# A change to a kernel

A Trainium2 kernel in raw Bass. Each change is traced through the code before it is run; then its result is given, and at the end why.

## The inputs

From the reference program:

~~~python
kernel_name = 'mk_macaron_d1_jaxref_r8_800db0'
~~~

The reference program's inputs, by name, type and shape:

~~~text
L0_attn_x: float32 [1, 2048, 128]
L0_attn_Wq: float32 [128, 128]
L0_attn_Wk: float32 [128, 128]
L0_attn_Wv: float32 [128, 128]
L0_attn_Wo: float32 [128, 128]
L0_attn_gn_weight: float32 [128]
L0_attn_gn_bias: float32 [128]
L0_ffn_Wqkv: float32 [6, 128, 3072]
L0_ffn_q_scale: float32 [6, 64]
L0_ffn_k_scale: float32 [6, 64]
L0_ffn_Wo: float32 [6, 1024, 128]
L0_ffn_ln_g: float32 [6, 128]
L0_ffn_ln_b: float32 [6, 128]
L0_ffn_W1: float32 [6, 128, 682]
L0_ffn_b1: float32 [6, 682]
L0_ffn_W2: float32 [6, 341, 128]
L0_ffn_b2: float32 [6, 128]
~~~

## The kernel

This version passes the check below. Parts that the changes do not touch are left out, as marked.

~~~python
import concourse.bass as bass
from concourse import mybir
from contextlib import ExitStack
P = 128
NTOK = 2048
DEPTH = 6
HEADS, DHEAD = 16, 64
INNER = HEADS * DHEAD
WIN = 32
CH = INNER // P
GT = 512
NG = NTOK // GT
TPL = NTOK // P
TILES = DEPTH * TPL
GROUPS = DEPTH * NG
HID = 341
HCH = [(0, 128), (128, 128), (256, HID - 256)]
KW = WIN + GT
RH = 8
RD = P // RH
AHEAD = 12
LAST = TILES + 8
def by_tile(per, n, it, add=0):
    v = per * n + add
    return v if it is None else it * (TPL * per) + v
def by_group(per, n, it, add=0):
    v = per * n + add
    return v if it is None else it * (NG * per) + v
def by_layer(per, n, it, add=0):
    v = per * n + add
    return v if it is None else it * per + v
def need(engine, sem, value):
    if not isinstance(value, int) or value > 0:
        engine.wait_ge(sem, value)
def after(engine, sem, per, m, k, it, s):
    if it is None and m >= (s + 1) * TILES:
        m, k = (s + 1) * TILES - 1, per - 1
    need(engine, sem, by_tile(per, m, it, k + 1))
def build_macaron(nc, x, w_qk, w_vt, w_out, q_rows, w1, w2, prm_ffn, w_ret, gn, tables, consts, mask_n, ident,
                  dec_a, dec_v, m_dram, out):
# ... lines 41 to 44 left out
    with ctx:
        def sb(name, shape, dt=fp32):
            return ctx.enter_context(nc.sbuf_tensor(name, shape, dt))
        def sem(name):
            return ctx.enter_context(nc.semaphore(name))
        QA = ctx.enter_context(nc.psum_tensor("QA", [P, 2, 512], fp32))
        VS = ctx.enter_context(nc.psum_tensor("VS", [P, 2, 512], fp32))
        TB = ctx.enter_context(nc.psum_tensor("TB", [P, 2, 512], fp32))
        FB = ctx.enter_context(nc.psum_tensor("FB", [P, 2, 512], fp32))
        X = sb("X", [P, NTOK])
# ... lines 55 to 61 stand in the diff
        PRF = sb("PRF", [P, 9])
        PRB = sb("PRB", [P, 7])
        QROW = sb("QROW", [P, 4 * DHEAD])
        TAB = sb("TAB", [P, 4, 4 * DHEAD])
# ... lines 66 to 68 left out
        QN = sb("QN", [P, 2, 4, 512])
        QT = sb("QT", [P, 2, CH, P])
        KT = sb("KT", [P, CH, KW])
        Z = sb("Z", [P, 2, 2 * GT])
        PT = sb("PT", [P, 2, CH, P])
# ... lines 74 to 86 left out
        MX = sb("MX", [P, 2, 2, CH])
        SM = sb("SM", [P, 2, 2, CH])
        RC = sb("RC", [P, 2, 2, CH])
        MASKN = sb("MASKN", [P, 2, 2, WIN], bf16)
# ... lines 91 to 93 left out
        LNB = sb("LNB", [P, 1])
        RST = sb("RST", [P, 24])
        BNS = sb("BNS", [P, 24])
        GN = sb("GN", [P, 3])
# ... lines 98 to 104 stand in the diff
        DV = KTF[:, 0:10 * P].rearrange("p (a n) -> p a n", n=P)
        DA = KTF[:, 1280:2304].rearrange("p (a n) -> p a n", n=P)
        RWT = KTF[:, 2304:2816].rearrange("p (a n) -> p a n", n=P)
        BLK = KTF[:, 2816:3072].rearrange("p (a n) -> p a n", n=P)
        B16, BDG = BLK[:, 0, :], BLK[:, 1, :]
        QNF = QN[:, :, :, :].rearrange("p a b n -> p (a b n)")
        QR, KR = QNF[:, 0:NTOK], QNF[:, NTOK:2 * NTOK]
        QD = QT[:, :, :, :].rearrange("p a b n -> p (a b n)")
        KD = Z[:, :, :].rearrange("p a n -> p (a n)").rearrange("p (a n) -> p a n", n=P)
        KV = V4[:, 0:2, :, :].rearrange("p a b n -> p (a b n)").rearrange("p (a n) -> p a n", n=2 * P)
        QM = V4[:, 2, :, :].rearrange("p (i b) (a n) -> p i (b a) n", i=2, n=P)
        AM = V4[:, 3, :, :].rearrange("p (i b) n -> p i b n", i=2)
# ... lines 117 to 129 stand in the diff
            sem(n) for n in ("s_qk", "s_vp", "s_st", "s_tt", "s_tt3", "s_pt", "s_o", "s_ot"))
        s_cen, s_var, s_up, s_dn, s_bv = sem("s_cen"), sem("s_var"), sem("s_up"), sem("s_dn"), sem("s_bv")
        s_t12, s_red, s_rm, s_nw, s_r = sem("s_t12"), sem("s_red"), sem("s_rm"), sem("s_nw"), sem("s_r")
        s_mx, s_z, s_sum, s_rc, s_res = sem("s_mx"), sem("s_z"), sem("s_sum"), sem("s_rc"), sem("s_res")
        s_xn, s_h, s_y, s_prb, s_w1 = sem("s_xn"), sem("s_h"), sem("s_y"), sem("s_prb"), sem("s_w1")
        s_sq, s_ve, s_te, s_te3, s_pe, s_ex, s_oe = (
            sem(n) for n in ("s_sq", "s_ve", "s_te", "s_te3", "s_pe", "s_ex", "s_oe"))
        s_rl, s_re, s_fsq, s_fl, s_frs, s_ge = (sem(n) for n in
                                                ("s_rl", "s_re", "s_fsq", "s_fl", "s_frs", "s_ge"))
        s_ts, s_add, s_qn, s_pn, s_kp = sem("s_ts"), sem("s_add"), sem("s_qn"), sem("s_pn"), sem("s_kp")
        s_rq, s_rqe, s_rkv, s_rkve, s_rqd, s_rkd = (sem(n) for n in
                                                    ("s_rq", "s_rqe", "s_rkv", "s_rkve", "s_rqd", "s_rkd"))
        s_qm, s_ra, s_am, s_ry, s_ru, s_rss, s_rsb = (sem(n) for n in
                                                      ("s_qm", "s_ra", "s_am", "s_ry", "s_ru", "s_rss", "s_rsb"))
        s_yn, s_yt, s_rtr = sem("s_yn"), sem("s_yt"), sem("s_rtr")
        s_gs1, s_gs1p, s_gs2, s_gs2p, s_gs4, s_gs5, s_gs6 = (sem(n) for n in
                                                            ("s_gs1", "s_gs1p", "s_gs2", "s_gs2p", "s_gs4",
                                                             "s_gs5", "s_gs6"))
        s_gy, s_ro, s_rox, s_fin_ps, s_fin = sem("s_gy"), sem("s_ro"), sem("s_rox"), sem("s_fin_ps"), sem("s_fin")
        s_bns = sem("s_bns")
        s_out_done, s_dchain, s_achain = sem("s_out_done"), sem("s_dchain"), sem("s_achain")
        block = ctx.enter_context(nc.Block())
        def pa(g):
            return QA[:, g, :] if g < 2 else VS[:, g - 2, :]
        def pb(g):
            return TB[:, g, :] if g < 2 else FB[:, g - 2, :]
# ... lines 156 to 159 left out
        HALVES = ((slice(0, 64), 0), (slice(64, 128), 1))
        def live(c, lag, it):
            return it is not None or 0 <= c - lag < TILES
        def group_of(c, first, it):
# ... lines 164 to 169 stand in the diff
        @block.sync
        def _(sp):
            sp.dma_start(XNAT, x[0].rearrange("(t p) c -> p t c", p=P)).then_inc(s_x_in, 16)
            sp.dma_start(CST[:, :, :], consts[:, 0:3, :]).then_inc(s_c_in, 16)
# ... lines 174 to 187 stand in the diff
            def up_weights(at):
                sp.dma_start(W1R[:, :], w1[at].rearrange("a p n -> (a p) n")).then_inc(s_wf, 16)
                sp.dma_start(PRF[:, :], prm_ffn[at].rearrange("a p n -> (a p) n")).then_inc(s_wf, 16)
            def q_rows_in(at):
# ... lines 192 to 200 stand in the diff
            def slot(c, it, s):
                n = s * TILES + c
# ... lines 203 to 208 stand in the diff
                nxt = slice(l, l + 1)
                if c % TPL == AHEAD:
                    sp.wait_ge(s_w1, by_layer(1, s * DEPTH + l - 1, it, 1))
                    sp.wait_ge(s_prb, by_layer(1, s * DEPTH + l - 1, it, 1))
                    up_weights(nxt)
                if c % TPL == TPL - 1:
                    sp.wait_ge(s_ts, by_tile(1, n, it, 1))
                    q_rows_in(nxt)
# ... lines 217 to 225 stand in the diff
            def stack(s):
                if s:
                    sp.wait_ge(s_y, NG + GROUPS)
                first = slice(0, 1)
                q_rows_in(first)
                for c in range(3):
                    table(c)
# ... lines 233 to 250 stand in the diff
            sp.wait_ge(s_z, TILES)
            sp.wait_ge(s_kp, TILES // 4)
            sp.dma_start(RWT, w_ret).then_inc(s_ret_in, 16)
            sp.dma_start(BLK, consts[:, 3:5, :]).then_inc(s_ret_in, 16)
            sp.dma_start(DA, dec_a).then_inc(s_ret_in, 16)
            sp.dma_start(DV, dec_v).then_inc(s_ret_in, 16)
            stack(1)
            sp.wait_ge(s_fin, 4)
            sp.dma_start(out[0].rearrange("(t p) c -> p t c", p=P), XNAT).then_inc(s_out_done, 16)
            sp.wait_ge(s_out_done, 16)
        @block.gpsimd
        def _(po):
            po.sem_inc(s_y, NG)
            po.memset(V4[:, 3, :, :], 0.0).then_inc(s_cst, 1)
            po.memset(EPS[:, :], 1e-5).then_inc(s_cst, 1)
            po.memset(ONE[:, 0:1], 0.0).then_inc(s_cst, 1)
            po.memset(ONE[:, 1:2], 1.0).then_inc(s_cst, 1)
            po.memset(LNB[:, :], 8.0 * 0.6931471805599453).then_inc(s_cst, 1)
            def slot(c, it, s):
                n = s * TILES + c
                def table():
                    po.wait_ge(s_tab[c % 4], by_group(16, (s * TILES + c) // 4, it, 16))
                    if c % TPL == 0:
                        po.wait_ge(s_qr, by_layer(16, n // TPL, it, 16))
                    po.tensor_tensor(TAB[:, c % 4, :], TAB[:, c % 4, :], QROW[:, :], ALU.mult).then_inc(s_ts, 1)
                def rot_add(k):
                    po.wait_ge(s_t12, by_tile(4, n, it, k + 1))
                    if k < 3:
                        after(po, s_tt, 3, n - 2, k, it, s)
                    else:
                        after(po, s_tt3, 1, n - 2, 0, it, s)
                    po.tensor_tensor(QN[:, n % 2, k, :], T1[:, k, :], T2[:, k, :], ALU.add).then_inc(s_add, 1)
                def norm_mult(lag, k):
                    m = n - lag
                    if k == 0:
                        po.wait_ge(s_r, by_tile(1, m, it, 1))
                    po.wait_ge(s_add, by_tile(4, m, it, k + 1))
                    po.tensor_tensor(heads(QN[:, m % 2, k, :]), heads(QN[:, m % 2, k, :]),
                                     RR[:, m % 2, 8 * k:8 * k + 8].unsqueeze(2).to_broadcast([P, 8, DHEAD]),
                                     ALU.mult).then_inc(s_qn, 1)
                def softmax_mult():
                    m = n - 3
                    po.wait_ge(s_rc, by_tile(1, m, it, 1))
                    for e in range(2):
                        pv = Z[:, m % 2, e * GT:(e + 1) * GT].rearrange("p (a c k) -> p a c k", a=2, c=CH)
                        po.tensor_tensor(pv, pv, RC[:, m % 2, e, :].unsqueeze(1).unsqueeze(3)
                                         .to_broadcast([P, 2, CH, WIN]), ALU.mult).then_inc(s_pn, 1)
                def last_keys():
                    m = n - 2
                    po.wait_ge(s_te3, by_tile(1, m, it, 1))
                    after(po, s_st, 1, m - 3, 0, it, s)
                    more = 0 if m % TPL == TPL - 1 else 1
                    po.tensor_tensor(KT[:, :, 0:WIN], KT[:, :, GT:GT + WIN],
                                     ONE[:, more:more + 1].unsqueeze(1).to_broadcast([P, CH, WIN]), ALU.mult)\
# ... lines 305 to 320 left out
                    rot_add(2)
                if live(c, 1, it):
                    norm_mult(1, 3)
                if live(c, 0, it):
# ... lines 325 to 335 stand in the diff
            stack(0)
            po.wait_ge(s_ret_in, 64)
            for n in range(TPL):
                if n % 4 == 0:
                    po.wait_ge(s_rqe, 2 * (n // 4 + 1))
                if n >= 2:
                    po.wait_ge(s_ra, n - 1)
                po.tensor_tensor(QM[:, n % 2, :, :], QR[:, n * P:(n + 1) * P].unsqueeze(1).to_broadcast([P, RH, P]), HM,
                                 ALU.mult).then_inc(s_qm, 1)
            stack(1)
        def ln_pe(pe, n):
            for k in range(NG + 1):
                if k < NG:
                    nc.tensor.matmul(pa(k), AVG, xg(k), start=True, stop=True).then_inc(s_lmu, 1)
                if k >= 1:
                    g = k - 1
                    pe.wait_ge(s_lsq, n * NG + g + 1)
                    nc.tensor.matmul(pb(g), AVG, T1[:, g, :], start=True, stop=True).then_inc(s_lvar, 1)
        def ln_act(ac, n):
            for k in range(NG + 1):
# ... lines 356 to 358 left out
                if k >= 1:
                    g = k - 1
                    ac.wait_ge(s_lvar, n * NG + g + 1)
                    nc.scalar.activation(T1[:, g, :], pb(g), ACT.Ln, bias=EPS[:, 0:1]).then_inc(s_lln, 1)
                    ac.wait_ge(s_lln, n * NG + g + 1)
                    nc.scalar.activation(T1[:, g, :], T1[:, g, :], ACT.Exp, scale=-0.5).then_inc(s_lrs, 1)
        def ln_dve(ve, n, shifted):
            for g in range(NG):
                ve.wait_ge(s_lmu, n * NG + g + 1)
                nc.vector.tensor_tensor(T2[:, g, :], xg(g), pa(g), ALU.subtract).then_inc(s_lxc, 1)
            for g in range(NG):
                ve.wait_ge(s_lrs, n * NG + g + 1)
                for rows, one in HALVES:
                    a = g * GT + (one if shifted else 0)
                    nc.vector.tensor_tensor(Y[rows, a:a + GT], T2[rows, g, :], T1[rows, g, :], ALU.mult)\
                        .then_inc(s_lnd, 1)
        @block.scalar
        def _(ac):
            def slot(c, it, s):
                n = s * TILES + c
                cen_g, up0_g, up1_g, up2_g = (group_of(c, first, it) for first in (8, 9, 10, 11))
# ... lines 380 to 383 left out
                def qk_out(lag, k):
# ... lines 385 to 393 left out
                    dst = QT[:, m % 2, lo:lo + 4, :] if k % 2 == 0 else \
                        KT[:, lo:lo + 4, WIN + j * P:WIN + (j + 1) * P]
                    nc.scalar.activation(dst, src, ACT.Copy).then_inc(s_te if k < 3 else s_te3, 1)
                def v_out(w):
                    m = n - 4
                    ac.wait_ge(s_vp, by_tile(4, m, it, w + 1))
                    after(ac, s_o, 1, m - 3, 0, it, s)
                    nc.scalar.activation(V4[:, m % 4, w, :], VS[:, w % 2, :], ACT.Copy).then_inc(s_ve, 1)
                def p_out(lag, i):
# ... lines 403 to 405 left out
                    nc.scalar.activation(PT[:, m % 2, 4 * i:4 * i + 4, :],
                                         TB[:, 0, :].rearrange("p (a n) -> p a n", n=P), ACT.Copy).then_inc(s_pe, 1)
                def gelu(g, m):
                    w = HCH[m][1]
                    ac.wait_ge(s_up, by_group(3, s * GROUPS + g, it, m + 1))
                    if m == 0 and g % NG == 0:
                        ac.wait_ge(s_prb, by_layer(1, s * DEPTH + g // NG, it, 1))
                    nc.scalar.activation(GE[0:w, :], FB[0:w, 0, :], ACT.Gelu, bias=PRB[0:w, 2 * m + 1:2 * m + 2])\
                        .then_inc(s_ge, 1)
                if up2_g is not None:
                    gelu(up2_g, 2)
                    ac.preload_act_table_set("natural_log_exp_and_others")
                if up0_g is not None:
                    ac.wait_ge(s_var, by_group(1, s * GROUPS + up0_g, it, 1))
                    nc.scalar.activation(RS[:, :], FB[:, 1, :], ACT.Ln, bias=EPS[:, 0:1]).then_inc(s_fl, 1)
                    ac.wait_ge(s_fl, by_group(1, s * GROUPS + up0_g, it, 1))
                    nc.scalar.activation(RS[:, :], RS[:, :], ACT.Exp, scale=-0.5).then_inc(s_frs, 1)
                if live(c, 5, it):
                    m = n - 5
                    ac.wait_ge(s_o, by_tile(1, m, it, 1))
                    nc.scalar.activation(ON[:, m % 2, :], TB[:, 1, 0:P], ACT.Copy).then_inc(s_oe, 1)
# ... lines 427 to 452 left out
                if cen_g is not None:
                    ac.wait_ge(s_cen, by_group(1, s * GROUPS + cen_g, it, 1))
                    nc.scalar.activation(SQF[:, :], FB[:, 0, :], ACT.Square).then_inc(s_fsq, 1)
                if up0_g is not None:
                    gelu(up0_g, 0)
                    ac.preload_act_table_set("natural_log_exp_and_others")
                if up1_g is not None:
                    gelu(up1_g, 1)
                    ac.preload_act_table_set("natural_log_exp_and_others")
# ... lines 462 to 471 left out
                if (c - 7) % TPL == 0 and (it is not None or c < TILES):
                    l = (c - 7) // TPL
                    ac.wait_ge(s_wf, by_layer(32, s * DEPTH + l, it, 32))
                    need(ac, s_up, by_group(3, s * GROUPS + l * NG, it))
                    nc.scalar.activation(W1[:, :], W1R[:, :], ACT.Copy, scale=PRF[:, 0:1]).then_inc(s_w1, 1)
# ... lines 477 to 494 stand in the diff
                ac.wait_ge(s_rq, r + 1)
                nc.scalar.activation(QR[:, r * GT:(r + 1) * GT], qk[:, 0, :], ACT.Copy).then_inc(s_rqe, 1)
                nc.scalar.activation(KR[:, r * GT:(r + 1) * GT], qk[:, 1, :], ACT.Copy).then_inc(s_rqe, 1)
                ac.wait_ge(s_rkv, r + 1)
                nc.scalar.activation(KV[:, 4 * r:4 * r + 4, :].rearrange("p (b a) n -> p b (a n)", b=2), kv[:, :, :],
                                     ACT.Copy).then_inc(s_rkve, 1)
            for n in range(TPL):
                ac.wait_ge(s_ry, n + 1)
                nc.scalar.activation(YN[:, n % 2, :], (FB[:, 0, 0:P] if n % 2 == 0 else QA[:, 1, 0:P]), ACT.Copy)\
                    .then_inc(s_yn, 1)
                ac.wait_ge(s_rtr, n + 1)
                nc.scalar.activation(Y2[:, n * P:(n + 1) * P], QA[:, 0, 0:P], ACT.Copy).then_inc(s_yt, 1)
# ... lines 507 to 516 left out
        def _(ve):
            def slot(c, it, s):
                n = s * TILES + c
                cen_g, up0_g, up1_g, up2_g = (group_of(c, first, it) for first in (8, 9, 10, 11))
# ... lines 521 to 553 left out
                def attn_residual(rows, one):
                    m = n - 4
                    a = (m % TPL) * P + one
                    return nc.vector.tensor_tensor(Y2[rows, a:a + P], TB[rows, 1, 0:P], Y[rows, a:a + P], ALU.add)
                def hidden(g, m):
                    w = HCH[m][1]
                    ve.wait_ge(s_ge, by_group(3, s * GROUPS + g, it, m + 1))
                    if m == 0 and g % NG == 0:
                        ve.wait_ge(s_prb, by_layer(1, s * DEPTH + g // NG, it, 1))
                    nc.vector.scalar_tensor_tensor(out=HB[0:w, m, :], in0=FB[0:w, 1, :],
                                                   scalar=PRB[0:w, 2 * m:2 * m + 1], in1=GE[0:w, :],
                                                   op0=ALU.add, op1=ALU.mult).then_inc(s_h, 1)
                if up2_g is not None:
                    hidden(up2_g, 2)
# ... lines 568 to 573 stand in the diff
                    m = n - 3
                    ve.wait_ge(s_ex, by_tile(1, m, it, 1))
                    for e in range(2):
                        nc.vector.tensor_reduce(SM[:, m % 2, e, :], Z[:, m % 2, e * GT:(e + 1) * GT].rearrange(
                            "p (a c k) -> p c a k", a=2, c=CH), AX.XY, ALU.add).then_inc(s_sum, 1)
# ... lines 579 to 584 left out
                    square_sum(3)
                    ve.wait_ge(s_red, by_tile(4, n, it, 4))
                    nc.vector.tensor_scalar_max(NRM[:, n % 2, :], SSQ[:, n % 2, :], 1e-24).then_inc(s_rm, 1)
                if up1_g is not None:
                    hidden(up1_g, 1)
                if live(c, 0, it):
                    rotate(3)
                if live(c, 2, it):
                    m = n - 2
                    ve.wait_ge(s_st, by_tile(1, m, it, 1))
                    after(ve, s_pt, 2, m - 2, 1, it, s)
                    for e in range(2):
                        nc.vector.tensor_reduce(MX[:, m % 2, e, :], VS[:, e, :].rearrange(
                            "p (a c k) -> p c a k", a=2, c=CH), AX.XY, ALU.max).then_inc(s_mx, 1)
                    for e in range(2):
                        ve.wait_ge(s_mx, by_tile(2, m, it, e + 1))
                        ins = nc.vector.tensor_tensor(
                            Z[:, m % 2, e * GT:(e + 1) * GT].rearrange("p (a c k) -> p a c k", a=2, c=CH),
                            VS[:, e, :].rearrange("p (a c k) -> p a c k", a=2, c=CH),
                            MX[:, m % 2, e, :].unsqueeze(1).unsqueeze(3).to_broadcast([P, 2, CH, WIN]), ALU.subtract)
# ... lines 605 to 607 left out
                if up2_g is not None:
                    g = up2_g % NG
                    ve.wait_ge(s_dn, by_group(1, s * GROUPS + up2_g, it, 1))
                    after(ve, s_vp, 4, s * TILES + 4 * up2_g + 4, 3, it, s)
                    for rows, one in HALVES:
                        a = g * GT + one
                        ins = nc.vector.scalar_tensor_tensor(out=Y[rows, a:a + GT], in0=FB[rows, 1, :],
                                                             scalar=PRB[rows, 6:7], in1=Y2[rows, a:a + GT],
                                                             op0=ALU.add, op1=ALU.add)
                    ins.then_inc(s_y, 1)
                if (c - 7) % TPL == 0 and (it is not None or c < TILES):
                    l = (c - 7) // TPL
                    ve.wait_ge(s_y, by_group(1, s * GROUPS + l * NG, it, NG))
                    ve.wait_ge(s_bv, by_layer(1, s * DEPTH + l, it, 1))
                    nc.vector.tensor_tensor(PRB[:, 0:4], FB[:, 0, 0:4], PRF[:, 2:6], ALU.add)
                    nc.vector.tensor_tensor(PRB[0:HCH[2][1], 4:6], FB[0:HCH[2][1], 0, 4:6], PRF[0:HCH[2][1], 6:8],
                                            ALU.add)
                    nc.vector.tensor_copy(PRB[:, 6:7], PRF[:, 8:9]).then_inc(s_prb, 1)
                if cen_g is not None:
                    ve.wait_ge(s_frs, by_group(1, s * GROUPS + cen_g, it, 1))
                    nc.vector.tensor_tensor(XN[:, :], FB[:, 0, :], RS[:, :], ALU.mult).then_inc(s_xn, 1)
# ... lines 629 to 634 left out
            def stack(s):
                ln_dve(ve, 2 * s, True)
                all_slots(ve, slot, s)
                ve.wait_ge(s_y, NG + (s + 1) * GROUPS)
                for g in range(NG):
                    for rows, one in HALVES:
                        a = g * GT + one
                        nc.vector.scalar_tensor_tensor(out=X[rows, g * GT:(g + 1) * GT], in0=Y[rows, a:a + GT],
                                                       scalar=0.5, in1=X[rows, g * GT:(g + 1) * GT],
                                                       op0=ALU.mult, op1=ALU.add).then_inc(s_xs, 1)
            def pads():
                nc.vector.memset(Y[64:128, 0:1], 0.0)
                nc.vector.memset(Y2[64:128, 0:1], 0.0)
            ve.wait_ge(s_cst, 5)
            pads()
# ... lines 650 to 663 stand in the diff
            nc.vector.memset(PTF[:, 0:2, :], 0.0).then_inc(s_rss, 1)
            ve.wait_ge(s_ret_in, 64)
            ve.wait_ge(s_gn_in, 16)
            for r in range(NG):
# ... lines 668 to 679 left out
            def decayed(n):
# ... lines 681 to 683 left out
                bank = TB if n % 2 == 0 else VS
                nc.vector.tensor_tensor(AM[:, n % 2, :, :], bank[:, :, :], DA.rearrange("p (b a) n -> p b (a n)", b=2),
                                        ALU.mult).then_inc(s_am, 1)
            decayed(0)
            for n in range(TPL):
                ve.wait_ge(s_ru, n + 1)
                ve.wait_ge(s_rss, n + 1)
                nc.vector.scalar_tensor_tensor(out=RSS, in0=RSS, scalar=GN[:, 2:3], in1=FB[:, 1, 0:P],
# ... lines 692 to 696 left out
                if n + 1 < TPL:
# ... lines 698 to 702 left out
            ve.wait_ge(s_yt, TPL)
# ... lines 704 to 717 left out
            for g in range(NG):
                ve.wait_ge(s_ro, g + 1)
                nc.vector.tensor_tensor(xg(g), xg(g), pa(g), ALU.add).then_inc(s_rox, 1)
# ... lines 721 to 724 left out
            for b in range(4):
                nc.vector.tensor_copy(XNAT.rearrange("p (a b) c -> p a (b c)", a=4)[:, b, :], pa(b))\
                    .then_inc(s_fin, 1)
        @block.tensor
        def _(pe):
            mm = nc.tensor.matmul
            def slot(c, it, s):
                n = s * TILES + c
                cen_g, up0_g, up1_g, up2_g = (group_of(c, first, it) for first in (8, 9, 10, 11))
                edge = c < AHEAD or c >= AHEAD + TILES - TPL
                def project_qk(k):
                    j = c % TPL
                    if k == 0 and j % 4 == 0 and (it is not None or c >= TPL):
                        pe.wait_ge(s_y, by_group(1, (n // TPL - 1) * NG + j // 4, it, NG + 1))
                    if j == 0:
                        pe.wait_ge(s_wq[k], by_layer(16, n // TPL, it, 16))
                    need(pe, s_t12, by_tile(4, n, it, k - 1))
                    mm(QA[:, k % 2, :], Y[:, j * P:(j + 1) * P], WQ[:, k, :], start=True, stop=True).then_inc(s_qk, 1)
                def attend():
# ... lines 744 to 749 left out
                    for b in range(CH):
                        e, prev, cq = b // 4, (b // 2) % 2 == 0, b % 2
                        hq = 2 * e + cq
                        for w in range(4):
                            if not prev:
                                v = V4[:, m % 4, w, hq * P:(hq + 1) * P]
                            elif w:
                                v = V4[:, m % 4, w - 1, hq * P:(hq + 1) * P]
                            else:
                                v = V4[:, (m - 1) % 4, 3, hq * P:(hq + 1) * P]
                            last = mm(TB[32 * w:32 * w + 32, 1, 0:P], PT[:, m % 2, b, 32 * w:32 * w + 32], v,
                                      start=(b == 0), stop=(b == CH - 1), tile_position=(0, 32 * w),
                                      skip_group_check=True)
                    last.then_inc(s_o, 1)
# ... lines 764 to 767 left out
                def p_transpose(lag, i):
# ... lines 769 to 780 left out
                    for b in range(4):
                        last = nc.tensor.transpose(TB[:, 0, b * P:(b + 1) * P],
                                                   Z[:, m % 2, (4 * i + b) * P:(4 * i + b + 1) * P], IDF)
                    last.then_inc(s_pt, 1)
# ... lines 785 to 792 stand in the diff
                        after(pe, s_z, 1, n - 3, 0, it, s)
                    else:
# ... lines 795 to 801 stand in the diff
                    m = n - lag
                    pe.wait_ge(s_qn, by_tile(4, m, it, k + 1))
                    if k == 0:
                        if edge:
# ... lines 806 to 808 left out
                    elif k == 1:
# ... lines 810 to 812 left out
                    elif k == 2:
# ... lines 814 to 819 left out
                    for b in range(4):
                        last = nc.tensor.transpose(TB[:, (0, 1, 1, 0)[k], b * P:(b + 1) * P],
                                                   QN[:, m % 2, k, b * P:(b + 1) * P], IDF)
                    last.then_inc(s_tt if k < 3 else s_tt3, 1)
                def mask_scores():
# ... lines 825 to 828 left out
                    for e in range(2):
                        mm(VS[:, e, :].rearrange("p (a c k) -> p a c k", a=2, c=CH), IDB[:, :],
                           MASKN[:, 0 if m % TPL == 0 else 1, :, :].unsqueeze(2).to_broadcast([P, 2, CH, WIN]),
                           start=True, stop=False, skip_group_check=True)
                def scores():
                    m = n - 2
                    j = m % 4
                    if j == 0 and m % TILES:
                        pe.wait_ge(s_kp, by_tile(1, m // 4, None) if it is None else it * 4 + m // 4)
                    pe.wait_ge(s_te3, by_tile(1, m, it, 1))
                    for ch in range(CH):
                        for e in range(2):
                            r = slice(64 * e, 64 * e + 64)
                            bank = VS[:, e, :].rearrange("p (a c k) -> p a c k", a=2, c=CH)
                            for w in range(4):
                                a = j * P + w * WIN
                                last = mm(bank[32 * w:32 * w + 32, :, ch, :], QT[r, m % 2, ch, w * WIN:(w + 1) * WIN],
                                          KT[r, ch, a:a + 2 * WIN].rearrange("p (a k) -> p a k", a=2), start=False,
                                          stop=(ch == CH - 1), tile_position=(64 * e, 32 * w), skip_group_check=True)
                    last.then_inc(s_st, 1)
                def ffn_centre():
# ... lines 850 to 855 stand in the diff
                def ffn_variance():
                    pe.wait_ge(s_y, by_group(1, s * GROUPS + cen_g, it, NG))
                    pe.wait_ge(s_fsq, by_group(1, s * GROUPS + cen_g, it, 1))
                    mm(FB[:, 1, :], AVG, SQF[:, :], start=True, stop=True).then_inc(s_var, 1)
                def ffn_up(g, m):
                    lo, w = HCH[m]
                    if m == 0:
                        if g % NG == 0:
                            pe.wait_ge(s_w1, by_layer(1, s * DEPTH + g // NG, it, 1))
                        pe.wait_ge(s_xn, by_group(1, s * GROUPS + g, it, 1))
                    else:
                        pe.wait_ge(s_h, by_group(3, s * GROUPS + g, it, m))
                    mm(FB[0:w, 0, :], W1[:, HID + lo:HID + lo + w], XN[:, :], start=True, stop=True)
                    mm(FB[0:w, 1, :], W1[:, lo:lo + w], XN[:, :], start=True, stop=True).then_inc(s_up, 1)
                def ffn_down(m):
                    w = HCH[m][1]
                    if m == 0:
                        if up2_g % NG == 0:
                            pe.wait_ge(s_w2, by_layer(16, s * DEPTH + up2_g // NG, it, 16))
                        pe.wait_ge(s_h, by_group(3, s * GROUPS + up2_g, it, 3))
# ... lines 876 to 881 stand in the diff
                    need(pe, s_ge, by_group(3, s * GROUPS + l * NG, it))
                    for i, (lo, w) in enumerate(HCH):
                        for gate in range(2):
                            at = gate * HID + lo
                            last = mm(FB[0:w, 0, 2 * i + gate:2 * i + gate + 1], W1R[:, at:at + w], PRF[:, 1:2],
                                      start=True, stop=True)
                    last.then_inc(s_bv, 1)
# ... lines 889 to 894 left out
                if live(c, 4, it):
                    p_transpose(4, 1)
                    project_v(0)
# ... lines 898 to 903 stand in the diff
                    qk_transpose(1, 0)
                    qk_transpose(1, 1)
                if live(c, 4, it):
                    project_v(2)
                    project_v(3)
                if live(c, 0, it):
                    project_qk(2)
                if up2_g is not None:
                    ffn_down(0)
                if live(c, 0, it):
                    project_qk(3)
                if up2_g is not None:
                    ffn_down(1)
# ... lines 917 to 920 left out
                if (c - 7) % TPL == 0 and (it is not None or c < TILES):
# ... lines 922 to 941 left out
                all_slots(pe, slot, s)
            pe.wait_ge(s_c_in, 16 * 3)
            pe.wait_ge(s_x_in, 16)
# ... lines 945 to 968 stand in the diff
            pe.wait_ge(s_ret_in, 64)
            pe.wait_ge(s_lnd, 4 * NG)
            pe.wait_ge(s_rss, 1)
            for r in range(NG):
                yr = Y[:, r * GT:(r + 1) * GT]
                qk, kv = (QA, VS) if r % 2 == 0 else (FB, TB)
# ... lines 975 to 977 left out
                mm(qk[:, 0, :], RWT[:, 0, :], yr, start=True, stop=True)
                mm(qk[:, 1, :], RWT[:, 1, :], yr, start=True, stop=True).then_inc(s_rq, 1)
                for c in range(4):
                    last = mm(kv[:, c // 2, (c % 2) * 256:(c % 2) * 256 + 256], yr[:, c * P:(c + 1) * P],
                              RWT[:, 1:3, :], start=True, stop=True)
                last.then_inc(s_rkv, 1)
            def within(n):
# ... lines 985 to 987 left out
                bank = TB if n % 2 == 0 else VS
                for b in range(2):
                    last = mm(bank[:, b, :].rearrange("p (h k) -> p h k", k=P), KR[:, n * P:(n + 1) * P],
                              QM[:, n % 2, 4 * b:4 * b + 4, :], start=True, stop=True)
                last.then_inc(s_ra, 1)
# ... lines 993 to 996 left out
            for n in range(TPL):
# ... lines 998 to 1001 left out
                mm(FB[:, 1, 0:P], KD[:, n, :], KV[:, n, P:2 * P], start=True, stop=True).then_inc(s_ru, 1)
                yb = FB[:, 0, :] if n % 2 == 0 else QA[:, 1, :]
# ... lines 1004 to 1007 left out
                mm(yb[:, 0:P], QD[:, n * P:(n + 1) * P], RSB[:, n % 2, :], start=True, stop=False,
                   skip_group_check=True)
                pe.wait_ge(s_am, n + 1)
                for h in range(RH):
                    last = mm(yb[:, h * RD:(h + 1) * RD], AM[:, n % 2, h // 4, (h % 4) * P:(h % 4 + 1) * P],
                              KV[:, n, P + h * RD:P + (h + 1) * RD], start=False, stop=(h == RH - 1),
                              skip_group_check=True)
                last.then_inc(s_ry, 1)
                if n + 2 < TPL:
# ... lines 1017 to 1022 left out
            mm(TB[:, 0, 0:1], B16, RST[:, 0:1], start=True, stop=True).then_inc(s_gs1p, 1)
            pe.wait_ge(s_gs2, 1)
            mm(TB[:, 1, 0:1], B16, RST[:, 5:6], start=True, stop=True).then_inc(s_gs2p, 1)
            for g in range(NG):
                pe.wait_ge(s_gy, g + 1)
                mm(pa(g), RWT[:, 3, :], Y2[:, g * GT:(g + 1) * GT], start=True, stop=True).then_inc(s_ro, 1)
# ... lines 1029 to 1031 left out
            for t in range(TPL):
                last = nc.tensor.transpose(pa(t // 4)[:, (t % 4) * P:(t % 4 + 1) * P], X[:, t * P:(t + 1) * P], IDF)
            last.then_inc(s_fin_ps, 1)
def shape_constants():
# ... lines 1036 to 1042 left out
    power = (t - NTOK // 2) / f32(WIN // 2)
# ... lines 1044 to 1046 left out
    ch = np.arange(DHEAD)
    d, sign = ch % 32, np.where(ch < 32, -1.0, 1.0)
    tables = np.concatenate([(cos * s64)[:, d], (sin * s64)[:, d] * sign,
                             (cos / s64)[:, d], (sin / s64)[:, d] * sign], axis=1).astype(f32)
    tables = tables.reshape(TPL, P, 4 * DHEAD)
# ... lines 1052 to 1055 left out
    rq = np.arange(P) % WIN
    mask_n = np.zeros((P, 2, 2, WIN), f32)
    mask_n[:, :, 0, :] = np.where(rq[:, None] <= np.arange(WIN)[None, :], 0, big)[:, None, :]
    mask_n[:, :, 1, :] = np.where(rq[:, None] >= np.arange(WIN)[None, :], 0, big)[:, None, :]
    mask_n[0:WIN, 0, 0, :] = big
# ... lines 1061 to 1070 left out
def kernel(**inputs):
# ... lines 1072 to 1080 left out
    half = INNER // 2
    w_qk = np.stack([wqkv[:, :, 0:half], wqkv[:, :, INNER:INNER + half], wqkv[:, :, half:INNER],
                     wqkv[:, :, INNER + half:2 * INNER]], axis=2)
    chunks = lambda v: v.reshape(DEPTH, CH, P, P).transpose(0, 2, 1, 3).reshape(DEPTH, P, CH * P)
    w_vt = chunks(wqkv[:, :, 2 * INNER:].transpose(0, 2, 1))
    w_out = chunks(a["L0_ffn_Wo"])
# ... lines 1087 to 1092 left out
    cols = lambda v: np.concatenate([v, np.zeros((DEPTH, pad), v.dtype)], axis=1).reshape(DEPTH, 3, P).transpose(0, 2, 1)
    prm_ffn = np.concatenate([a["L0_ffn_ln_g"][:, :, None], a["L0_ffn_ln_b"][:, :, None],
                              np.stack([cols(b1[:, :HID]), cols(b1[:, HID:])], axis=3).reshape(DEPTH, P, 6),
# ... lines 1096 to 1107 left out
    m_dram = nc.dram_tensor("m_dram", (DEPTH, P, 4 * 512), mb.dt.float32).ap()
# ... lines 1109 to 1112 left out
~~~

## The check

Each version is built for the chip and then run in the instruction-level simulator with its race detector on. The run must end, and the outputs must be finite and agree with the reference within bounds. A version can fail by a data race, a semaphore race, a deadlock, NaN or inf, wrong values, a read of memory that it has not written, or a refusal by the build. The simulator fills memory that was never written with NaN and refuses most reads of bytes that still belong to an earlier tile. The race detector takes semaphore waits and drains, with what follows from them, as order. Queue order serves between TensorE's matmuls and transposes, except in the row-tile case below; on another engine it does not order a compute instruction's write after an earlier compute instruction's read, whatever the distance. It also counts as data races, when nothing orders them, two engines on one PSUM bank and 32-partition quadrant, reads included; two matmuls from different row tiles of one tiling mode into one bank and quadrant; and two Pool instructions in which different Q7 cores both read or both write the same 16 partitions, the cores being counted from each operand's start partition. A wait on an engine's compute instruction covers its earlier compute instructions. Most reads of SBUF or PSUM bytes last written under another tensor's name are refused, padding included.

## Change 1, to the kernel above

~~~diff
--- before.py
+++ after.py
@@ -55,7 +55,8 @@
         Y = sb("Y", [P, 1 + NTOK])
         Y2 = sb("Y2", [P, 1 + NTOK])
         WQ = sb("WQ", [P, 4, 512])
-        MW = sb("MW", [P, 4, 512])
+        MW = sb("MW", [P, 2, 4, 512])
+        WS = sb("WS", [P, 2, INNER])
         W1R = sb("W1R", [P, 2 * HID])
         W1 = sb("W1", [P, 2 * HID])
         W2 = sb("W2", [P, 3, P])
@@ -98,7 +99,6 @@
         ONE = sb("ONE", [P, 2])
         IDF, AVG, CEN = CST[:, 0, :], CST[:, 1, :], CST[:, 2, :]
         XNAT = V4[:, 0, :, :].rearrange("p a (b c) -> p (a b) c", c=P)
-        WS = KT[:, :, :].rearrange("p a n -> p (a n)")[:, 0:4 * INNER].rearrange("p (a b n) -> p a b n", a=2, b=2)
         KTF = KT[:, :, :].rearrange("p a n -> p (a n)")
         DQ, DK = KTF[:, 0:P], KTF[:, P:2 * P]
         HM = KTF[:, 2 * P:10 * P].rearrange("p (a n) -> p a n", n=P)
@@ -117,13 +117,14 @@
         PTF = PT[:, :, :, :].rearrange("p a b n -> p (a b n)").rearrange("p (a n) -> p a n", n=P)
         RSS, RSB, YN = PTF[:, 0, :], PTF[:, 1:3, :], PTF[:, 3:5, :]
         s_x_in, s_c_in, s_gn_in = sem("s_x_in"), sem("s_c_in"), sem("s_gn_in")
-        s_ws = [sem("s_ws0"), sem("s_ws1")]
+        s_ws = sem("s_ws")
         s_ms = [sem("s_ms0"), sem("s_ms1")]
         s_wq = [sem(f"s_wq{k}") for k in range(4)]
         s_mw, s_wf, s_w2, s_qr, s_ret_in = sem("s_mw"), sem("s_wf"), sem("s_w2"), sem("s_qr"), sem("s_ret_in")
         s_tab = [sem(f"s_tab{k}") for k in range(4)]
         s_cst, s_k0, s_xt_ps, s_xt = sem("s_cst"), sem("s_k0"), sem("s_xt_ps"), sem("s_xt")
         s_mm, s_mea, s_med = sem("s_mm"), sem("s_mea"), sem("s_med")
+        s_mp, s_mo = sem("s_mp"), sem("s_mo")
         s_lmu, s_lxc, s_lsq, s_lvar = sem("s_lmu"), sem("s_lxc"), sem("s_lsq"), sem("s_lvar")
         s_lln, s_lrs, s_lnd, s_xs = sem("s_lln"), sem("s_lrs"), sem("s_lnd"), sem("s_xs")
         s_qk, s_vp, s_st, s_tt, s_tt3, s_pt, s_o, s_ot = (
@@ -164,6 +165,10 @@
             if (c - first) % 4 or not (it is not None or 0 <= (c - first) // 4 < GROUPS):
                 return None
             return (c - first) // 4
+        def fold_piece(c, s):
+            if s or c % 4 or not 4 <= c < 4 + 4 * CH // 2 * (DEPTH - 1):
+                return None
+            return (c - 4) // TPL + 1, (c - 4) // 4 % 4
         def all_slots(engine, slot, s):
             for c in range(LAST):
                 slot(c, None, s)
@@ -174,14 +179,19 @@
             sp.dma_start(MASKN[:, :, :, :], mask_n).then_inc(s_c_in, 16)
             sp.dma_start(IDB[:, :], ident).then_inc(s_c_in, 16)
             def fold_in(l):
-                if l >= 2:
-                    sp.wait_ge(s_mm, l - 1)
-                sp.dma_start(WS[:, l % 2, 0, :], w_vt[l]).then_inc(s_ws[l % 2], 16)
-                sp.dma_start(WS[:, l % 2, 1, :], w_out[l]).then_inc(s_ws[l % 2], 16)
+                if l == 1:
+                    sp.wait_ge(s_mm, 1)
+                elif l >= 2:
+                    sp.wait_ge(s_mp, 4 * (l - 1))
+                sp.dma_start(WS[:, 0, :], w_vt[l]).then_inc(s_ws, 16)
+                sp.dma_start(WS[:, 1, :], w_out[l]).then_inc(s_ws, 16)
             def fold_out(l):
-                sp.wait_ge(s_mea, 2 * (l + 1))
-                sp.wait_ge(s_med, 2 * (l + 1))
-                sp.dma_start(m_dram[l], QN[:, l % 2, :, :].rearrange("p a n -> p (a n)")).then_inc(s_ms[l % 2], 16)
+                if l == 0:
+                    sp.wait_ge(s_mea, 2)
+                    sp.wait_ge(s_med, 2)
+                else:
+                    sp.wait_ge(s_mo, 4 * l)
+                sp.dma_start(m_dram[l], MW[:, l % 2, :, :].rearrange("p a n -> p (a n)")).then_inc(s_ms[l % 2], 16)
             def down_weights(at):
                 sp.dma_start(W2[:, :, :].rearrange("p a n -> p (a n)"),
                              w2[at].rearrange("a p n -> (a p) n")).then_inc(s_w2, 16)
@@ -192,9 +202,8 @@
                 sp.dma_start(QROW[:, :], q_rows[at].rearrange("a p n -> (a p) n")).then_inc(s_qr, 16)
             def qk_weights(at, k):
                 sp.dma_start(WQ[:, k, :], w_qk[at, :, k, :].rearrange("a p n -> (a p) n")).then_inc(s_wq[k], 16)
-            def v_weights(at):
-                sp.dma_start(MW[:, :, :].rearrange("p a n -> p (a n)"),
-                             m_dram[at].rearrange("a p n -> (a p) n")).then_inc(s_mw, 16)
+            def v_weights(l):
+                sp.dma_start(MW[:, l % 2, :, :].rearrange("p a n -> p (a n)"), m_dram[l]).then_inc(s_mw, 16)
             def table(c):
                 j = c % TPL
                 sp.dma_start(TAB[:, c % 4, :], tables[j]).then_inc(s_tab[c % 4], 16)
@@ -203,6 +212,14 @@
                 if live(c + 3, 0, it):
                     need(sp, s_t12, by_tile(4, n - 1, it, 4))
                     table(c + 3)
+                if s == 0 and c % TPL == 2 and c < TILES:
+                    fold_out(c // TPL)
+                    if 1 <= c // TPL < DEPTH - 1:
+                        fold_in(c // TPL + 1)
+                if s == 1 and c % TPL == 4 and c // TPL + 1 < DEPTH:
+                    if c // TPL:
+                        sp.wait_ge(s_vp, 4 * (TILES + c // TPL * TPL))
+                    v_weights(c // TPL + 1)
                 if not AHEAD <= c < AHEAD + TILES - TPL:
                     return
                 l = (c - AHEAD) // TPL + 1
@@ -217,9 +234,6 @@
                     for k in range(4):
                         sp.wait_ge(s_qk, by_tile(4, n, it, k + 1))
                         qk_weights(nxt, k)
-                if (c - 4) % TPL == TPL - 1:
-                    sp.wait_ge(s_vp, by_tile(4, n - 4, it, 4))
-                    v_weights(nxt)
                 if (c - 11) % TPL == TPL - 4:
                     sp.wait_ge(s_dn, by_group(1, s * GROUPS + (c - 11) // 4, it, 1))
                     down_weights(nxt)
@@ -233,18 +247,15 @@
                 for k in range(4):
                     qk_weights(first, k)
                 if s == 0:
-                    for l in range(DEPTH):
-                        if l >= 1:
-                            fold_in(l)
-                        fold_out(l)
-                    sp.wait_ge(s_ms[0], 16)
-                v_weights(first)
+                    fold_in(1)
+                else:
+                    sp.wait_ge(s_ms[0], 16 * 3)
+                    sp.wait_ge(s_ms[1], 16 * 3)
+                    v_weights(0)
                 up_weights(first)
                 down_weights(first)
                 if s == 0:
                     sp.dma_start(GN[:, :], gn).then_inc(s_gn_in, 16)
-                    sp.wait_ge(s_ms[0], 16 * 3)
-                    sp.wait_ge(s_ms[1], 16 * 3)
                 all_slots(sp, slot, s)
             fold_in(0)
             stack(0)
@@ -325,11 +336,7 @@
                     rot_add(3)
                     norm_mult(0, 0)
             def stack(s):
-                if s == 0:
-                    po.wait_ge(s_mm, DEPTH)
-                    po.wait_ge(s_ms[0], 16 * 3)
-                    po.wait_ge(s_ms[1], 16 * 3)
-                else:
+                if s:
                     po.wait_ge(s_rox, NG)
                 po.memset(KT[:, :, 0:WIN], 0.0).then_inc(s_k0, 1)
                 all_slots(po, slot, s)
@@ -477,18 +484,15 @@
             def stack(s):
                 ln_act(ac, 2 * s)
                 ac.wait_ge(s_lnd, 4 * NG * s + 2 * NG)
-                ac.preload_act_table_set("natural_log_exp_and_others")
                 all_slots(ac, slot, s)
             ac.wait_ge(s_cst, 5)
-            for l in range(DEPTH):
-                bank = pb if l % 2 == 0 else pa
-                ac.wait_ge(s_mm, l + 1)
-                if l >= 2:
-                    ac.wait_ge(s_ms[l % 2], 16 * (l // 2))
-                for hq in range(2):
-                    nc.scalar.activation(QN[:, l % 2, :, hq * P:(hq + 1) * P],
-                                         bank(hq).rearrange("p (a n) -> p a n", n=P), ACT.Copy).then_inc(s_mea, 1)
+            ac.preload_act_table_set("natural_log_exp_and_others")
+            ac.wait_ge(s_mm, 1)
+            for hq in range(2):
+                nc.scalar.activation(MW[:, 0, :, hq * P:(hq + 1) * P],
+                                     pb(hq).rearrange("p (a n) -> p a n", n=P), ACT.Copy).then_inc(s_mea, 1)
             stack(0)
+            ac.preload_act_table_set("natural_log_exp_and_others")
             ln_act(ac, 1)
             for r in range(NG):
                 qk, kv = (QA, VS) if r % 2 == 0 else (FB, TB)
@@ -568,6 +572,16 @@
                 if live(c, 0, it):
                     rotate(0)
                     rotate(1)
+                if fold_piece(c, s):
+                    l, p = fold_piece(c, s)
+                    ve.wait_ge(s_mp, 4 * (l - 1) + p + 1)
+                    if l >= 2:
+                        ve.wait_ge(s_ms[l % 2], 16 * (l // 2))
+                        ve.wait_ge(s_vp, 4 * TPL * (l - 1))
+                    nc.vector.tensor_copy(
+                        MW[:, l % 2, 2 * (p % 2):2 * (p % 2) + 2, :].rearrange("p q (e c n) -> p e c q n", e=2, c=2)
+                        [:, :, p // 2, :, :], FB[:, :, 0:2 * P].rearrange("p e (q n) -> p e q n", q=2)).then_inc(s_mo, 1)
+                if live(c, 0, it):
                     square_sum(0)
                     square_sum(1)
                 if live(c, 3, it):
@@ -650,14 +664,10 @@
             ve.wait_ge(s_xt_ps, 1)
             for b in range(4):
                 nc.vector.tensor_copy(X[:, b * GT:(b + 1) * GT], pa(b)).then_inc(s_xt, 1)
-            for l in range(DEPTH):
-                bank = pb if l % 2 == 0 else pa
-                ve.wait_ge(s_mm, l + 1)
-                if l >= 2:
-                    ve.wait_ge(s_ms[l % 2], 16 * (l // 2))
-                for hq in range(2, 4):
-                    nc.vector.tensor_copy(QN[:, l % 2, :, hq * P:(hq + 1) * P],
-                                          bank(hq).rearrange("p (a n) -> p a n", n=P)).then_inc(s_med, 1)
+            ve.wait_ge(s_mm, 1)
+            for hq in range(2, 4):
+                nc.vector.tensor_copy(MW[:, 0, :, hq * P:(hq + 1) * P],
+                                      pb(hq).rearrange("p (a n) -> p a n", n=P)).then_inc(s_med, 1)
             stack(0)
             ve.wait_ge(s_xs, 2 * NG)
             ln_dve(ve, 1, False)
@@ -785,8 +795,12 @@
                 def project_v(w):
                     m = n - 4
                     j = m % TPL
+                    l = m // TPL % DEPTH
                     if j == 0 and w == 0:
-                        pe.wait_ge(s_mw, by_layer(16, m // TPL, it, 16))
+                        if s:
+                            pe.wait_ge(s_mw, 16 * (l + 1))
+                        elif l:
+                            pe.wait_ge(s_mo, 4 * l)
                     if w < 2:
                         if edge:
                             after(pe, s_ve, 4, n - 5, 2 + w, it, s)
@@ -795,7 +809,7 @@
                         after(pe, s_ve, 4, m, w - 2, it, s)
                     a = j * P + w * WIN
                     for q in range(4):
-                        last = mm(VS[32 * q:32 * q + 32, w % 2, :], Y[:, a:a + WIN], MW[:, q, :], start=True,
+                        last = mm(VS[32 * q:32 * q + 32, w % 2, :], Y[:, a:a + WIN], MW[:, l % 2, q, :], start=True,
                                   stop=True, tile_position=(0, 32 * q), skip_group_check=True)
                     last.then_inc(s_vp, 1)
                 def qk_transpose(lag, k):
@@ -850,6 +864,8 @@
                     g = cen_g % NG
                     pe.wait_ge(s_res, by_group(4, s * GROUPS + cen_g, it, 4))
                     need(pe, s_ge, by_group(3, s * GROUPS + cen_g, it))
+                    if fold_piece(c, s):
+                        pe.wait_ge(s_mo, (c - 4) // 4 + 1)
                     if g == 0:
                         pe.wait_ge(s_prb, by_layer(1, s * DEPTH + cen_g // NG, it, 1))
                     mm(FB[:, 0, :], CEN, Y2[:, g * GT:(g + 1) * GT], start=True, stop=True).then_inc(s_cen, 1)
@@ -876,6 +892,21 @@
                     last = mm(FB[:, 1, :], W2[0:w, m, :], HB[0:w, m, :], start=(m == 0), stop=(m == 2))
                     if m == 2:
                         last.then_inc(s_dn, 1)
+                def fold_weights(l, p):
+                    if p == 0:
+                        pe.wait_ge(s_ws, 32 * (l + 1))
+                    if c >= 12:
+                        pe.wait_ge(s_y, NG + (c - 12) // 4 + 1)
+                    if c % TPL == 8:
+                        pe.wait_ge(s_prb, c // TPL + 1)
+                        pe.wait_ge(s_mo, (c - 4) // 4)
+                    for ch in (2 * p, 2 * p + 1):
+                        for e in range(2):
+                            r = slice(64 * e, 64 * e + 64)
+                            at = ch % 2 * P
+                            last = mm(FB[:, e, at:at + P], WS[r, 0, ch * P:(ch + 1) * P], WS[r, 1, ch * P:(ch + 1) * P],
+                                      start=True, stop=True, tile_position=(64 * e, 0), skip_group_check=True)
+                    last.then_inc(s_mp, 1)
                 def ffn_bias():
                     l = (c - 7) // TPL
                     pe.wait_ge(s_wf, by_layer(32, s * DEPTH + l, it, 32))
@@ -898,6 +929,8 @@
                     project_v(1)
                 if live(c, 5, it):
                     out_transpose()
+                if fold_piece(c, s):
+                    fold_weights(*fold_piece(c, s))
                 if live(c, 0, it):
                     project_qk(1)
                 if live(c, 1, it):
@@ -945,24 +978,17 @@
             for t in range(TPL):
                 last = nc.tensor.transpose(pa(t // 4)[:, (t % 4) * P:(t % 4 + 1) * P], XNAT[:, t, :], IDF)
             last.then_inc(s_xt_ps, 1)
-            for l in range(DEPTH):
-                bank = pb if l % 2 == 0 else pa
-                pe.wait_ge(s_ws[l % 2], 32 * (l // 2 + 1))
-                if l == 1:
-                    pe.wait_ge(s_xt, 4)
-                if l >= 2:
-                    pe.wait_ge(s_mea, 2 * (l - 1))
-                    pe.wait_ge(s_med, 2 * (l - 1))
-                for ch in range(CH):
-                    for e in range(2):
-                        r = slice(64 * e, 64 * e + 64)
-                        last = mm(bank(2 * e + ch // 4)[:, (ch % 4) * P:(ch % 4 + 1) * P],
-                                  WS[r, l % 2, 0, ch * P:(ch + 1) * P], WS[r, l % 2, 1, ch * P:(ch + 1) * P],
-                                  start=True, stop=True, tile_position=(64 * e, 0), skip_group_check=True)
-                last.then_inc(s_mm, 1)
+            pe.wait_ge(s_ws, 32)
+            for ch in range(CH):
+                for e in range(2):
+                    r = slice(64 * e, 64 * e + 64)
+                    last = mm(pb(2 * e + ch // 4)[:, (ch % 4) * P:(ch % 4 + 1) * P],
+                              WS[r, 0, ch * P:(ch + 1) * P], WS[r, 1, ch * P:(ch + 1) * P],
+                              start=True, stop=True, tile_position=(64 * e, 0), skip_group_check=True)
+            last.then_inc(s_mm, 1)
             pe.wait_ge(s_xt, 4)
-            pe.wait_ge(s_mea, 2 * DEPTH)
-            pe.wait_ge(s_med, 2 * DEPTH)
+            pe.wait_ge(s_mea, 2)
+            pe.wait_ge(s_med, 2)
             stack(0)
             pe.wait_ge(s_xs, 2 * NG)
             ln_pe(pe, 1)
~~~

### Trace

1. The hunks in order.
- MW becomes [P, 2, 4, 512]; WS becomes its own tensor [P, 2, INNER] and no longer aliases KT.
- `s_ws` becomes one semaphore; `s_mp` and `s_mo` are new; `fold_piece` is new.
- SP: `fold_in`, `fold_out` and `v_weights` are rewritten; folds and MW loads move into the slots; the old `v_weights(nxt)` goes; the stack prologue changes.
- Pool: stack 0's waits before the KT memset go.
- ACT: only layer 0 is evacuated up front, into MW[:, 0]; the table preload moves.
- DVE: a fold copy from FB to MW enters the slot; the prologue handles layer 0 only.
- PE: `project_v` indexes MW by layer parity; `ffn_centre` gains a wait; `fold_weights` writes FB; the prologue handles layer 0 only.

2. Space. MW grows by 8 KiB and WS adds 8 KiB per partition. Several allocations are left out, so no total can be formed. The semaphore count rises by one.

3. `fold_piece`. The bound `4 + 4 * CH // 2 * (DEPTH - 1)` is 4 + 16*5 = 84. So c = 4, 8, 12, 16 give l=1, p=0..3; c=20 gives l=2, p=0; c=80 gives l=5, p=3. That is 20 pieces, so `s_mp` and `s_mo` both end at 20.

4. WS and `s_ws`. `fold_in(0)` adds 32, and PE waits 32 before the layer 0 matmuls. `fold_in(1)` waits `s_mm` 1, which follows that wait. PE waits 64 at c=4. `fold_in(2)`, in SP slot 18, waits `s_mp` 4, reached at c=16 after the 64 wait. PE waits 96 at c=20. Each pair of loads is issued only after the preceding total was waited for, and after WS has been read. This closes.

5. Fold layout. For p=3, ch is 6 and 7, q is 2 and 3, and p//2 = 1. The copy writes `MW[:, l%2, 2:4]` at columns e*256 + 128. The old form put ch=6 at q = 2 and hq = 2e+1, which is the same place. Both operands are [P, 2, 2, 128], and DVE may read PSUM and write SBUF. The values are right.

6. Does the fold collide in FB? The two row tiles go to separate banks, e=0 to bank 0 and e=1 to bank 1. At c=4, PE writes and DVE copies after `s_mp`. The next PE write is `ffn_bias` at c=7. Before it, `project_qk(1)` at c=5 needs `s_t12` >= 20, which includes `rotate(3)` of tile 4, later on DVE than the copy. At c=8, PE waits `s_prb` 1 and `s_mo` 1; then the centre waits `s_mo` 2. At c=12, `s_y` NG+1 covers group 0's last read. At c=24, the waits are NG+4, `s_prb` 2 and `s_mo` 5, which match five earlier pieces. This closes.

7. Can DVE and PE block each other at c=12? The copy stands after `rotate(1)`, which needs `project_qk(1)`, issued by PE after the fold. The fold waits only on `s_y` from DVE slot 11. The copy waits for `s_mp`, already issued, and the centre then waits for `s_mo`. There is no cycle.

8. MW in stack 0. Layer 0 is written by ACT and DVE, and PE waits `s_mea` 2 and `s_med` 2. At c=20 the l=2 copy into MW[0] waits `s_ms[0]` 16, the store issued in SP slot 2, and `s_vp` 64, which is tiles 0..15, done by c=19. At c=36 the l=3 copy waits `s_ms[1]` 16 and `s_vp` 128. `project_v` at c=20 waits `s_mo` 4, reached at c=16; at c=84 it waits 20, reached at c=80. Stores of one parity are separated by these waits, so `s_ms` is unambiguous. This closes.

9. Removed Pool waits. KT no longer holds WS and QN no longer holds fold results, so the memset and `rot_add` lose no needed order.

10. MW in stack 1, bytes. SP waits 48 on both `s_ms`, so m_dram is complete. `v_weights(0)` writes MW[0] and `v_weights(1)`, at c=4, writes MW[1]; both are free after `s_y` NG+GROUPS. At c=20, `s_vp` 4*(96+16) = 448 frees MW[0] for layer 2. Buffer reuse closes.

11. MW in stack 1, the semaphore. All six loads use `.then_inc(s_mw, 16)`, and PE runs `pe.wait_ge(s_mw, 16 * (l + 1))`. Is each load ordered after the wait for the one before? `v_weights(0)` is issued in the prologue. SP then reaches slot 4, whose `need(sp, s_t12, by_tile(4, n - 1, it, 4))` covers the rotation of local tile 3. That needs PE's `project_qk` in slot 3. PE's only printed wait on `s_mw` is in `project_v`, first reached at c=4. `if c // TPL: sp.wait_ge(s_vp, ...)` is skipped for c=4. So `v_weights(1)` can be issued while `v_weights(0)` has not been shown complete.

12. What the wait for 16 then means. The Trainium skill's DMA page says that a DMA's 16 increments come from engines finishing independently, and that completion is not FIFO per issuing engine; with two DMAs in flight on one semaphore, the later one can fill the count of the earlier. PE's wait for 16 at local tile 0 can thus be met by increments from both loads, with MW[0] only partly landed.

13. Does it recur? At c=20, SP waits `s_vp` 448, reached by PE at c=19. PE waits for 32 only at c=20. So `v_weights(2)` may be issued before `v_weights(1)` is known complete, and the wait for 32 is ambiguous too. The earlier `s_vp` wait shows layer 0's reads, not layer 1's load. The same holds for c=36, 52 and 68.

14. Could an unprinted line order it? SP's printed prologue from `v_weights(0)` onward has no wait on `s_mw`, and the old single-buffer form issued each load only after `s_vp` of the preceding layer, behind PE's wait. Double buffering drops that link. Left-out PE and DVE lines cannot be judged, but the printed `project_v` holds the `s_mw` wait.

15. ACT preload. It moves ahead of the layer normalisations; lines 507–516 are left out, but a moved preload changes no buffer or semaphore.

16. Weighing. Space, FB sharing, layout and stack 0 hold. The fault is the shared `s_mw` with two loads in flight, a structural lack of order independent of timing. Forecast: a semaphore race at the `s_mw` wait in stack 1; the MW read exposed by it is a secondary data race.

Verdict before the run: it fails with a semaphore race (chance of passing: 9 in 100).

### Result

The version passed the check. It also gave the right result on a Trainium2 chip.

## Why change 1 passed

A near version failed with a data race:

~~~text
PsumBankConflict: PSUM bank conflict (core 0): PE WRITE(FB) and the earlier PE WRITE(FB) both use PSUM bank 7, partitions 0-31, and nothing orders them: the earlier instruction is PE instruction #268 and engine PE is only synchronized with PE instructions through #249. PSUM collision: two Tensor Engine matmuls from different row tiles (stationary operands at SBUF partitions 0 and 64, tiling mode 64x128) write the same PSUM bank quadrant (partitions 0-127 and 0-127) without ordering. The PE array runs different row tiles of one tiling mode concurrently; on trn2 this is NRT error 1004 (PSUM_COLLISION) at 4 or more fp32 columns per matmul and silently wrong sums at 1-2 columns.
[cut]
~~~

From that version to this one (the hunks that bear on the fault; 5 others are left out):

~~~diff
--- before.py
+++ after.py
@@ -573,4 +573,14 @@
                     rotate(0)
                     rotate(1)
+                if fold_piece(c, s):
+                    l, p = fold_piece(c, s)
+                    ve.wait_ge(s_mp, 4 * (l - 1) + p + 1)
+                    if l >= 2:
+                        ve.wait_ge(s_ms[l % 2], 16 * (l // 2))
+                        ve.wait_ge(s_vp, 4 * TPL * (l - 1))
+                    nc.vector.tensor_copy(
+                        MW[:, l % 2, 2 * (p % 2):2 * (p % 2) + 2, :].rearrange("p q (e c n) -> p e c q n", e=2, c=2)
+                        [:, :, p // 2, :, :], FB[:, :, 0:2 * P].rearrange("p e (q n) -> p e q n", q=2)).then_inc(s_mo, 1)
+                if live(c, 0, it):
                     square_sum(0)
                     square_sum(1)
@@ -594,13 +604,4 @@
                 if live(c, 0, it):
                     rotate(3)
-                if fold_piece(c, s):
-                    l, p = fold_piece(c, s)
-                    ve.wait_ge(s_mp, 4 * (l - 1) + p + 1)
-                    if l >= 2:
-                        ve.wait_ge(s_ms[l % 2], 16 * (l // 2))
-                        ve.wait_ge(s_vp, 4 * TPL * (l - 1))
-                    nc.vector.tensor_copy(
-                        MW[:, l % 2, 2 * (p % 2):2 * (p % 2) + 2, :].rearrange("p q (e c n) -> p e c q n", e=2, c=2)
-                        [:, :, p // 2, :, :], FB[:, 1, :].rearrange("p (e q n) -> p e q n", e=2, q=2)).then_inc(s_mo, 1)
                 if live(c, 2, it):
                     m = n - 2
@@ -897,11 +898,12 @@
                     if c >= 12:
                         pe.wait_ge(s_y, NG + (c - 12) // 4 + 1)
-                    elif c >= 8:
-                        pe.wait_ge(s_mo, 1)
+                    if c % TPL == 8:
+                        pe.wait_ge(s_prb, c // TPL + 1)
+                        pe.wait_ge(s_mo, (c - 4) // 4)
                     for ch in (2 * p, 2 * p + 1):
                         for e in range(2):
                             r = slice(64 * e, 64 * e + 64)
-                            at = (2 * e + ch % 2) * P
-                            last = mm(FB[:, 1, at:at + P], WS[r, 0, ch * P:(ch + 1) * P], WS[r, 1, ch * P:(ch + 1) * P],
+                            at = ch % 2 * P
+                            last = mm(FB[:, e, at:at + P], WS[r, 0, ch * P:(ch + 1) * P], WS[r, 1, ch * P:(ch + 1) * P],
                                       start=True, stop=True, tile_position=(64 * e, 0), skip_group_check=True)
                     last.then_inc(s_mp, 1)
~~~

The easiest break is the fold's pair of row tiles. `fold_weights` uses `tile_position=(64 * e, 0)`, so e=0 and e=1 are different row tiles. `FB[:, e, at:at + P]` gives each its own PSUM bank, and the DVE copy reads both banks through `FB[:, :, 0:2 * P]`.

The near version wrote `FB[:, 1, at:at + P]` for both, with columns chosen by `(2 * e + ch % 2) * P`. Its message names FB, bank 7, and stationary operands at partitions 0 and 64. Counting QA, VS, TB and FB at two banks each, bank 7 is `FB[:, 1]`. The pair is likely neighbouring e=0 and e=1 matmuls of one fold. The rule is in the message and on the skill's PSUM page: different row tiles of one tiling mode may not share a bank and quadrant unordered, even in disjoint columns.

`s_mw` likely holds through the tables. `table(3)` follows `v_weights(0)` on SP, Pool waits for it on `s_tab[3]`, and tile 3's rotation then leads to SP's `s_t12` wait before `v_weights(1)`. The DMA page says an engine's semaphore write lands after all its earlier writes; both copies span 128 partitions, so by its rule each uses all 16 engines.

The trace in hindsight. Steps 11 to 14 went wrong. Step 11 quoted `need(sp, s_t12, by_tile(4, n - 1, it, 4))` but followed it only to `project_qk`, assuming that PE's `s_mw` wait was the only way to learn that a load had landed. Tile 3's rotation also needs `TAB`, and Pool's `po.wait_ge(s_tab[c % 4], ...)` covers `table(3)`, issued after `v_weights(0)`.

Step 12 cited "not FIFO per issuing engine" without the condition beside it: the skill's example is a later k = 1 copy after a k = 16 one. Here a full count from a later 16-engine copy shows that each engine's earlier writes landed.

Step 13 fails likewise: later tables separate `v_weights(1)` from `v_weights(2)`. Step 16 built its forecast on these steps and is false too: the check reported neither the semaphore race nor the MW data race that it named.

Step 6 did give the right reason for the two FB banks, and its counts hold.

To carry over. When two loads share a semaphore, follow the issuing queue's waits back through later DMAs on that queue, and compare how many engines each uses, before calling the count ambiguous. When matmuls of different row tiles move into a shared PSUM tensor, check that each row tile has its own bank, or that a wait or an explicit drain orders them.
